# A change to a kernel

A Trainium2 kernel in raw Bass. Each change is traced through the code before it is run; then its result is given, and at the end why.

## The inputs

The reference program's inputs, by name, type and shape:

~~~text
L0_attn_x: float32 [4, 512, 128]
L0_attn_ln1_g: float32 [128]
L0_attn_ln1_b: float32 [128]
L0_attn_ln2_g: float32 [128]
L0_attn_ln2_b: float32 [128]
L0_attn_tm_mix_k: float32 [128]
L0_attn_tm_mix_v: float32 [128]
L0_attn_tm_mix_r: float32 [128]
L0_attn_time_decay: float32 [128]
L0_attn_time_first: float32 [128]
L0_attn_wk: float32 [128, 128]
L0_attn_wv: float32 [128, 128]
L0_attn_wr: float32 [128, 128]
L0_attn_wo: float32 [128, 128]
L0_attn_cm_mix_k: float32 [128]
L0_attn_cm_mix_r: float32 [128]
L0_attn_cwk: float32 [128, 512]
L0_attn_cwv: float32 [512, 128]
L0_attn_cwr: float32 [128, 128]
L0_ffn_w_router: float32 [16, 128]
L0_ffn_gate_up_proj: float32 [16, 128, 512]
L0_ffn_down_proj: float32 [16, 256, 128]
L0_ffn_w_gate: float32 [256, 128]
L0_ffn_w_up: float32 [256, 128]
L0_ffn_w_down: float32 [128, 256]
~~~

## The kernel

This version passes the check below. Parts that the changes do not touch are left out, as marked.

~~~python
from contextlib import ExitStack
import concourse.bass as bass
from concourse import mybir
ALU = mybir.AluOpType
ACT = mybir.ActivationFunctionType
AX = mybir.AxisListType
F32 = mybir.dt.float32
BF16 = mybir.dt.bfloat16
I32 = mybir.dt.int32
P = 128
EPS = 1e-5
ROUND = float(2 ** 23)
LOWEST = -1e38
def macaron_kernel(nc, t_in, out):
    x_in = t_in["L0_attn_x"]
    NB, T, D = x_in.shape
    assert D == P and T % P == 0
    J = T // P
    NT = NB * J
    E, _, F2 = t_in["L0_ffn_gate_up_proj"].shape
    FM = F2 // 2
    FC = FM // P
    FS = t_in["L0_ffn_w_gate"].shape[0]
    SC = FS // P
    CF = t_in["L0_attn_cwk"].shape[1]
    CC = CF // P
    NBLK = NT + E - 1
    WMIX = ("k", "v", "r")
    KD = 2
    ctx = ExitStack()
    with ctx:
        def sb(name, shape, dt=F32):
            return ctx.enter_context(nc.sbuf_tensor(name, shape, dt))
        def sem(name):
            return ctx.enter_context(nc.semaphore(name))
        bank = [ctx.enter_context(nc.psum_tensor(f"bank{i}", [P, 512], F32)) for i in range(8)]
        slots_dram = nc.dram_tensor("slots_dram", [NBLK * P, D], F32, kind="Internal").ap()
        moe_dram = nc.dram_tensor("moe_dram", [NBLK * P, D], F32, kind="Internal").ap()
        gate_up = sb("gate_up", [P, E, F2])
        down = sb("down", [P, E, FC, D])
        w_gate_raw = sb("w_gate_raw", [P, SC, D])
        w_up_raw = sb("w_up_raw", [P, SC, D])
        w_down_raw = sb("w_down_raw", [P, FS])
        w_router_raw = sb("w_router_raw", [E, D])
        w_gateT = sb("w_gateT", [P, SC, P])
        w_upT = sb("w_upT", [P, SC, P])
        w_downT = sb("w_downT", [P, SC, D])
        w_routerT = sb("w_routerT", [P, E])
        w_tm = {m: sb(f"w{m}", [P, D]) for m in WMIX}
        w_now = {m: sb(f"w{m}_now", [P, D]) for m in WMIX}
        w_prev = {m: sb(f"w{m}_prev", [P, D]) for m in WMIX}
        wo = sb("wo", [P, D])
        cwk = sb("cwk", [P, CF])
        cwr = sb("cwr", [P, D])
        cwv = sb("cwv", [P, CC, D])
        VEC = ["ln1_g", "ln1_b", "ln2_g", "ln2_b", "tm_mix_k", "tm_mix_v", "tm_mix_r",
               "time_decay", "time_first", "cm_mix_k", "cm_mix_r"]
        vec = {v: sb(v, [P, 1]) for v in VEC}
        one_minus = sb("one_minus", [P, 3])
        decay_exp = sb("decay_exp", [P, 1])
        decay = sb("decay", [P, 1])
        decay_row = sb("decay_row", [P, T])
        ident = sb("ident", [P, P])
        before = sb("before", [P, P], BF16)
        ones = sb("ones", [P, P], BF16)
        rank = sb("rank", [P, E])
        carry = sb("carry", [P, E, NT])
        block_no = sb("block_no", [1, NBLK])
        half_neg = sb("half_neg", [P, 2 * NT])
        ones_row = sb("ones_row", [P, E])
        zero_rows = sb("zero_rows", [P, 8 * D])
        X = sb("X", [P, NT, D])
        xn = sb("xn", [P, NT, D])
        xs = sb("xs", [P, NT, D])
        xnT = sb("xnT", [P, NB, T])
        yg = xs
        stats = sb("stats", [P, NT, 6])
        mv = sb("mv", [P, NT, 2])
        veps = sb("veps", [P, 2 * NT])
        rstd = sb("rstd", [P, 2 * NT])
        best = sb("best", [P, NT])
        th_score = sb("th_score", [P, NT])
        score = sb("score", [P, NT])
        is_best = sb("is_best", [P, NT, E])
        ranked = sb("ranked", [P, NT, E])
        top_rank = sb("top_rank", [P, NT])
        onehot = sb("onehot", [P, NT, E], BF16)
        count = sb("count", [P, E])
        blocks_f = sb("blocks_f", [P, E])
        blocks = sb("blocks", [P, E])
        block_end = sb("block_end", [P, E + 1])
        steps = sb("steps", [P, E, NT])
        tile_start = sb("tile_start", [P, E, NT])
        slot_all = sb("slot_all", [P, NT, E])
        slot_sel = sb("slot_sel", [P, NT, E])
        slot_f = sb("slot_f", [P, NT])
        slot = sb("slot", [P, NT], I32)
        past = sb("past", [1, NBLK, E - 1])
        block_expert_f = sb("block_expert_f", [1, NBLK])
        block_expert = sb("block_expert", [1, NBLK], I32)
        sg = [sb(f"sg{c}", [P, T]) for c in range(SC)]
        act = [sb(f"act{c}", [P, T]) for c in range(SC)]
        NXB = 4
        xb = [sb(f"xb{i}", [P, D]) for i in range(NXB)]
        xbT = [sb(f"xbT{i}", [P, P]) for i in range(2)]
        mg = [sb(f"mg{i}", [P, FM]) for i in range(2)]
        ma = [sb(f"ma{i}", [P, FM]) for i in range(2)]
        maT = [sb(f"maT{i}", [P, FC, P]) for i in range(2)]
        yb = [sb(f"yb{i}", [P, D]) for i in range(NXB)]
        def tiles(ap, b):
            return ap[:, J * b:J * b + J, :]
        def flat(ap, b):
            return ap[:, J * b:J * b + J, :].rearrange("p t d -> p (t d)")
        def two(name, shape):
            return [sb(f"{name}{i}", shape) for i in range(2)]
        a_stats = two("a_stats", [P, J, 6])
        a_mv = two("a_mv", [P, J, 2])
        a_veps = two("a_veps", [P, 2 * J])
        a_rstd = two("a_rstd", [P, 2 * J])
        h1 = [tiles(xn, i) for i in range(2)]
        a_in = [tiles(xn, 2 + i) for i in range(2)]
        x2 = [xnT[:, i, :].rearrange("p (t d) -> p t d", d=D) for i in range(2)]
        h2 = [xnT[:, 2 + i, :].rearrange("p (t d) -> p t d", d=D) for i in range(2)]
        dh = sg
        kk = [zero_rows[:, 0:T], zero_rows[:, T:2 * T], act[0], act[1]]
        h1T = two("h1T", [P, T + 1])
        peak = two("peak", [P, T + 1])
        d_now = two("d_now", [P, T])
        d_old = two("d_old", [P, T])
        d_out = two("d_out", [P, T])
        d_neg = two("d_neg", [P, T])
        d_pos = d_out
        e2b, e1b, e2, e1 = d_now, d_old, d_neg, d_pos
# ... lines 134 to 150 left out
        s_wsh = sem("s_wsh")
        s_wmoe = sem("s_wmoe")
        s_watt = sem("s_watt")
        s_zero_set = sem("s_zero_set")
# ... lines 155 to 174 left out
        s_slot = sem("s_slot")
        s_bexp = sem("s_bexp")
        s_scat = sem("s_scat")
        s_sgu = sem("s_sgu")
# ... lines 179 to 181 left out
        s_sres = sem("s_sres")
        s_xb = [sem(f"s_xb{i}") for i in range(NXB)]
        s_xbTp = sem("s_xbTp")
        s_xbT = sem("s_xbT")
        s_mgu = sem("s_mgu")
        s_mg = sem("s_mg")
        s_ma = sem("s_ma")
        s_maTp = sem("s_maTp")
        s_maT = sem("s_maT")
        s_my = sem("s_my")
        s_yb = sem("s_yb")
        s_yst = [sem(f"s_yst{i}") for i in range(NXB)]
        s_yg = [sem(f"s_yg{b}") for b in range(NB)]
        s_x1 = sem("s_x1")
        s_out = sem("s_out")
        ATT = ["a_stats", "a_mv", "a_veps", "a_rstd", "a_norm", "h1Tp", "h1T", "k", "v", "r", "th_r", "peak",
               "d_now", "d_out", "d_old", "d_neg", "d_pos", "e2b", "e1b", "e2", "e1", "kv", "aa", "bb",
               "num_new", "num_old", "den_old", "den", "num", "rden", "wkv", "rw", "wo", "x2", "c_stats",
               "c_mv", "c_veps", "c_rstd", "h2", "h2Tp", "h2T", "dh", "mix_k", "mix_r", "cwk", "pos_kk",
               "kk_d", "kk_g", "rr", "th_rr", "cwv", "x12", "rcv", "x_att"]
        sa = {n: sem("s_" + n + "_a") for n in ATT}
        s_edge = sem("s_edge")
        s_omix = sem("s_omix")
        s_wmix = sem("s_wmix")
        s_dexp = sem("s_dexp")
        s_prep = sem("s_prep")
        x_dram = x_in.rearrange("b (t p) d -> b p t d", p=P)
        out_dram = out.rearrange("b (t p) d -> b p t d", p=P)
        block = ctx.enter_context(nc.Block())
        @block.sync
        def _(sp):
            for b in range(NB):
                sp.dma_start(tiles(X, b), x_dram[b]).then_inc(s_x[b], 16)
                if b == 0:
                    sp.dma_start(w_router_raw[:, :], t_in["L0_ffn_w_router"]).then_inc(s_wsh, 16)
                    sp.dma_start(w_gate_raw[:, :, :], t_in["L0_ffn_w_gate"].rearrange(
                        "(c p) d -> p c d", p=P)).then_inc(s_wsh, 16)
                    sp.dma_start(w_up_raw[:, :, :], t_in["L0_ffn_w_up"].rearrange(
                        "(c p) d -> p c d", p=P)).then_inc(s_wsh, 16)
                    sp.dma_start(w_down_raw[:, :], t_in["L0_ffn_w_down"]).then_inc(s_wsh, 16)
            sp.wait_ge(s_zero_set, 1)
            q = 0
            while q < NBLK * P:
                n = min(8 * P, NBLK * P - q)
                sp.dma_start(slots_dram[q:q + n, :].rearrange("(p r) d -> p (r d)", p=P),
                             zero_rows[:, :n // P * D]).then_inc(s_zeroed, 16)
                q += n
            for e in range(0, E, 4):
                sp.dma_start(gate_up[:, e:e + 4, :], t_in["L0_ffn_gate_up_proj"][e:e + 4].rearrange(
                    "e h f -> h e f")).then_inc(s_wmoe, 16)
                sp.dma_start(down[:, e:e + 4, :, :], t_in["L0_ffn_down_proj"][e:e + 4].rearrange(
                    "e (c p) d -> p e c d", p=P)).then_inc(s_wmoe, 16)
            for v in VEC:
                sp.dma_start(vec[v][:, :], t_in["L0_attn_" + v].rearrange("(p a) -> p a", a=1)
                             ).then_inc(s_watt, 16)
            for m in WMIX:
                sp.dma_start(w_tm[m][:, :], t_in["L0_attn_w" + m]).then_inc(s_watt, 16)
            sp.dma_start(wo[:, :], t_in["L0_attn_wo"]).then_inc(s_watt, 16)
            sp.dma_start(cwk[:, :], t_in["L0_attn_cwk"]).then_inc(s_watt, 16)
            sp.dma_start(cwr[:, :], t_in["L0_attn_cwr"]).then_inc(s_watt, 16)
            sp.dma_start(cwv[:, :, :], t_in["L0_attn_cwv"].rearrange("(c p) d -> p c d", p=P)
                         ).then_inc(s_watt, 16)
            def load_block(n, i):
                sp.dma_start(xb[n % NXB][:, :], slots_dram[bass.ts(i, P), :]).then_inc(s_xb[n % NXB], 16)
            def run_blocks(v):
                sp.wait_ge(s_scat, 16 * NT * (v + 1))
                o = v * NBLK
                for i in range(NXB):
                    if v:
                        sp.wait_ge(s_xbTp, o + i - NXB + 1)
                    load_block(o + i, i)
                loops = (NBLK - NXB) // NXB
                with sp.Fori(0, loops) as r:
                    for k in range(NXB):
                        sp.wait_ge(s_xbTp, r * NXB + (o + k + 1))
                        load_block(o + k, r * NXB + (NXB + k))
                for i in range(NXB * (loops + 1), NBLK):
                    sp.wait_ge(s_xbTp, o + i - NXB + 1)
                    load_block(o + i, i)
            run_blocks(0)
            run_blocks(1)
            for b in range(NB):
                sp.wait_ge(s_x1, NB + b + 1)
                sp.dma_start(out_dram[b], tiles(X, b)).then_inc(s_out, 16)
            sp.wait_ge(s_out, 16 * NB)
        @block.gpsimd
        def _(g):
            g.memset(zero_rows[:, :], 0.0).then_inc(s_zero_set, 1)
            g.memset(ident[:, :], 0.0).then_inc(s_cmem, 1)
            g.memset(before[:, :], 1.0).then_inc(s_cmem, 1)
            g.memset(carry[:, :, :], 1.0).then_inc(s_cmem, 1)
# ... lines 273 to 280 left out
            g.wait_ge(s_cmem, 3)
            g.affine_select(out=ident[:, :], in_=ident[:, :], compare_op=ALU.not_equal, fill=1.0,
                            base=0, pattern=[[-1, P]], channel_multiplier=1).then_inc(s_const, 1)
            g.affine_select(out=before[:, :], in_=before[:, :], compare_op=ALU.is_gt, fill=0.0,
# ... lines 285 to 288 left out
            def rsqrt_ffn(v):
                for b in range(NB):
                    n = v * NB + b + 1
                    g.wait_ge(s_mv, n)
                    g.tensor_scalar(veps[:, J * b:J * b + J], mv[:, J * b:J * b + J, 1], EPS, None,
                                    ALU.add).then_inc(s_veps, 1)
                    g.wait_ge(s_veps, n)
                    g.tensor_tensor(rstd[:, J * b:J * b + J], veps[:, J * b:J * b + J],
                                    half_neg[:, 0:J], ALU.pow).then_inc(s_rstd, 1)
            def scatter(v):
                if v == 0:
                    g.wait_ge(s_zeroed, 16 * ((NBLK + 7) // 8))
                g.wait_ge(s_slot, v + 1)
                for b in range(NB):
                    g.wait_ge(s_xs, v * NB + b + 1)
                    for t in range(J * b, J * b + J):
                        g.indirect_dma_start(
                            out=slots_dram, out_offset=bass.IndirectOffsetOnAxis(ap=slot[:, t:t + 1], axis=0),
                            in_=xs[:, t, :], in_offset=None).then_inc(s_scat, 16)
            def gather(v):
                for k in range(NXB):
                    g.wait_ge(s_yst[k], 16 * len([i for i in range((v + 1) * NBLK) if i % NXB == k]))
                for t in range(NT):
                    g.indirect_dma_start(
                        out=yg[:, t, :], out_offset=None, in_=moe_dram,
                        in_offset=bass.IndirectOffsetOnAxis(ap=slot[:, t:t + 1], axis=0)
                    ).then_inc(s_yg[t // J], 16)
            def rwkv():
                def rstd_in(b):
                    i, n = b % 2, b + 1
                    g.wait_ge(sa["a_mv"], n)
                    g.tensor_scalar(a_veps[i][:, 0:J], a_mv[i][:, :, 1], EPS, None, ALU.add)
                    g.tensor_scalar(a_veps[i][:, J:2 * J], a_mv[i][:, :, 1], 1.0 + EPS, EPS * EPS,
                                    ALU.mult, ALU.add).then_inc(sa["a_veps"], 1)
                    g.wait_ge(sa["a_veps"], n)
                    if b >= 2:
                        g.wait_ge(sa["a_norm"], b - 1)
                    g.tensor_tensor(a_rstd[i][:, :], a_veps[i][:, :], half_neg[:, 0:2 * J], ALU.pow
                                    ).then_inc(sa["a_rstd"], 1)
                def rstd_mid(b):
                    i, n = b % 2, b + 1
                    g.wait_ge(sa["c_mv"], n)
                    g.tensor_scalar(c_veps[i][:, :], c_mv[i][:, :, 1], EPS, None, ALU.add
                                    ).then_inc(sa["c_veps"], 1)
                    g.wait_ge(sa["c_veps"], n)
                    if b >= 2:
                        g.wait_ge(sa["h2"], b - 1)
                    g.tensor_tensor(c_rstd[i][:, :], c_veps[i][:, :], half_neg[:, 0:J], ALU.pow
                                    ).then_inc(sa["c_rstd"], 1)
                def differences(b):
# ... lines 339 to 345 left out
                    if b >= 2:
                        g.wait_ge(sa["num_new"], b - 1)
                    g.tensor_scalar(d_neg[i][:, :], d_out[i][:, :], 0.0, None, ALU.min
                                    ).then_inc(sa["d_neg"], 1)
                    g.wait_ge(sa["d_neg"], n)
                    g.tensor_tensor(d_pos[i][:, :], d_out[i][:, :], d_neg[i][:, :], ALU.subtract
                                    ).then_inc(sa["d_pos"], 1)
                def change(b):
                    i, n = b % 2, b + 1
                    g.wait_ge(sa["h2T"], n)
                    if b >= 2:
                        g.wait_ge(sa["mix_r"], b - 1)
                    g.tensor_tensor(dh[i][:, :], h2T[i][:, 1:T + 1], h2T[i][:, 0:T], ALU.subtract
                                    ).then_inc(sa["dh"], 1)
# ... lines 360 to 376 left out
                def squares(b):
                    n = b + 1
                    for c in range(CC - KD, CC):
                        g.wait_ge(sa["pos_kk"], CC * b + c + 1)
                        g.tensor_tensor(kk[c][:, :], kk[c][:, :], kk[c][:, :], ALU.mult
                                        ).then_inc(sa["kk_g"], 1)
                def two_inputs(b):
                    i, n = b % 2, b + 1
                    g.wait_ge(sa["x2"], n)
                    g.tensor_tensor(flat(X, b), flat(X, b), x2[i][:, :, :].rearrange("p t d -> p (t d)"),
                                    ALU.add).then_inc(sa["x12"], 1)
# ... lines 388 to 413 left out
            gather(1)
        @block.scalar
        def _(a):
            a.wait_ge(s_wtp, 1)
            a.copy(w_gateT[:, :, :].rearrange("p c f -> p (c f)"), bank[2][:, 0:FS])
            a.copy(w_upT[:, :, :].rearrange("p c f -> p (c f)"), bank[3][:, 0:FS])
            a.copy(w_downT[:, :, :].rearrange("p c d -> p (c d)"), bank[4][:, 0:SC * D])
            a.copy(w_routerT[:, :], bank[5][:, 0:E]).then_inc(s_wt, 1)
            def ffn_front(v):
                for b in range(NB):
                    a.wait_ge(s_xnTp, v * NB + b + 1)
                    a.copy(xnT[:, b, :], bank[b % 2][:, :]).then_inc(s_xnT, 1)
                a.wait_ge(s_best, v + 1)
                a.activation(th_score[:, :], best[:, :], ACT.Tanh, scale=0.5).then_inc(s_thsc, 1)
                for b in range(NB):
                    if b == 0:
                        a.wait_ge(s_score, v + 1)
                    if v:
                        a.wait_ge(s_x1, NB * v)
                    for t in range(J * b, J * b + J):
                        i = a.activation(xs[:, t, :], xn[:, t, :], ACT.Copy, scale=score[:, t:t + 1])
                    i.then_inc(s_xs, 1)
                for b in range(NB):
                    for c in range(SC):
                        n = (v * NB + b) * SC + c
                        a.wait_ge(s_sgu, n + 1)
                        if n >= SC:
                            a.wait_ge(s_sact, n + 1 - SC)
                        a.activation(sg[c][:, :], bank[2 + 2 * c][:, :], ACT.Silu).then_inc(s_ssilu, 1)
            def moe(v):
                def silu(i, k):
                    n = v * NBLK + i
                    a.wait_ge(s_mgu, n + 1)
                    if not isinstance(i, int) or n >= 2:
                        a.wait_ge(s_ma, n - 1)
                    a.activation(mg[k % 2][:, :], bank[2 + k % 2][:, 0:FM], ACT.Silu).then_inc(s_mg, 1)
                def turn(i, k):
                    n = v * NBLK + i
                    a.wait_ge(s_maTp, n + 1)
                    if not isinstance(i, int) or n >= 2:
                        a.wait_ge(s_my, n - 1)
                    a.copy(maT[k % 2][:, :, :].rearrange("p c f -> p (c f)"),
                           bank[4 + k % 2][:, 0:FM]).then_inc(s_maT, 1)
                def store(i, k):
                    a.wait_ge(s_yb, v * NBLK + i + 1)
                    a.dma_start(moe_dram[bass.ts(i, P), :], yb[k % NXB][:, :]
                                ).then_inc(s_yst[k % NXB], 16)
                o = v * NBLK
                LAG = 3
                for i in range(LAG + 1):
                    silu(i, o + i)
                    if i:
                        turn(i - 1, o + i - 1)
                store(0, o)
                first = LAG + 1
                loops = (NBLK - first) // NXB
                with a.Fori(0, loops) as r:
                    for k in range(NXB):
                        i = r * NXB + (first + k)
                        silu(i, o + first + k)
                        turn(i - 1, o + first + k - 1)
                        store(i - LAG, o + first + k - LAG)
                for i in range(first + loops * NXB, NBLK + LAG):
                    if i < NBLK:
                        silu(i, o + i)
                    if i <= NBLK:
                        turn(i - 1, o + i - 1)
                    store(i - LAG, o + i - LAG)
            def rwkv():
                def exp_row(b, name, out_, in_, scale=1.0, bias=0.0):
                    a.activation(out_[b % 2][:, :], in_[b % 2][:, :], ACT.Exp, scale=scale, bias=bias
                                 ).then_inc(sa[name], 1)
                def turned_in(b):
                    i, n = b % 2, b + 1
                    a.wait_ge(sa["h1Tp"], n)
                    if b == 0:
                        a.wait_ge(s_watt, 16 * (len(VEC) + 7))
                        a.wait_ge(s_edge, 1)
                    if b >= 2:
                        a.wait_ge(sa["r"], b - 1)
                    a.activation(h1T[i][:, 1:T + 1], bank[0][:, :], ACT.Identity,
                                 scale=vec["ln1_g"][:, 0:1], bias=vec["ln1_b"][:, 0:1]
                                 ).then_inc(sa["h1T"], 1)
                def turned_mid(b):
                    i, n = b % 2, b + 1
                    a.wait_ge(sa["h2Tp"], n)
                    if b >= 2:
                        a.wait_ge(sa["mix_r"], b - 1)
                    a.activation(h2T[i][:, 1:T + 1], bank[5][:, :], ACT.Identity,
                                 scale=vec["ln2_g"][:, 0:1], bias=vec["ln2_b"][:, 0:1]
                                 ).then_inc(sa["h2T"], 1)
                def state_exps(b):
                    n = b + 1
                    a.wait_ge(sa["d_now"], n)
                    if b >= 2:
                        a.wait_ge(sa["bb"], b - 1)
                    exp_row(b, "e2b", e2b, d_now)
                    a.wait_ge(sa["d_old"], n)
                    if b == 0:
                        a.wait_ge(s_prep, 1)
                    exp_row(b, "e1b", e1b, d_old, bias=decay[:, 0:1])
# ... lines 515 to 527 left out
                def relus(b):
                    for c in range(CC):
                        a.wait_ge(sa["cwk"], CC * b + c + 1)
                        if b >= 1:
                            a.wait_ge(sa["cwv"], b)
                        a.activation(kk[c][:, :], bank[6 + c % 2][:, :], ACT.Relu
                                     ).then_inc(sa["pos_kk"], 1)
                def gate(b):
                    a.wait_ge(sa["rr"], b + 1)
                    if b >= 2:
                        a.wait_ge(sa["rcv"], b - 1)
                    a.activation(th_rr[b % 2][:, :], bank[4][:, :], ACT.Tanh, scale=0.5
                                 ).then_inc(sa["th_rr"], 1)
# ... lines 541 to 559 left out
        def _(d):
# ... lines 561 to 573 left out
            def scale_ffn(v, b):
                d.wait_ge(s_rstd, v * NB + b + 1)
                for t in range(J * b, J * b + J):
                    i = d.tensor_scalar(xn[:, t, :], X[:, t, :], mv[:, t, 0:1], rstd[:, t:t + 1],
                                        ALU.subtract, ALU.mult)
                i.then_inc(s_xn, 1)
            def route(v):
                c = [v * 12]
                def done(ins):
                    c[0] += 1
                    ins.then_inc(s_rt, 1)
                    d.wait_ge(s_rt, c[0])
# ... lines 586 to 595 left out
                                top_rank[:, :].unsqueeze(2).to_broadcast([P, NT, E]),
                                ALU.is_equal).then_inc(s_onehot, 1)
                d.wait_ge(s_thsc, v + 1)
                d.tensor_scalar(score[:, :], th_score[:, :], 1.0, 0.5, ALU.add, ALU.mult
                                ).then_inc(s_score, 1)
                total = bank[6][:, 0:NT * E].rearrange("p (t e) -> p e t", e=E)
                d.wait_ge(s_count, v + 1)
                done(d.tensor_reduce(count[:, :], total, AX.X, ALU.add))
                done(d.tensor_scalar(blocks_f[:, :], count[:, :], (P - 1) / 2.0, 1.0 / P, ALU.add,
                                     ALU.mult))
                done(d.tensor_scalar(blocks[:, :], blocks_f[:, :], ROUND, -ROUND, ALU.add, ALU.add))
                done(d.tensor_tensor_scan(block_end[:, 1:E + 1], ones_row[:, :], blocks[:, :], 0.0,
                                          ALU.mult, ALU.add))
                d.tensor_copy(steps[:, :, 1:NT], total[:, :, 0:NT - 1])
                done(d.tensor_scalar(steps[:, :, 0], block_end[:, 0:E], float(P), None, ALU.mult))
                done(d.tensor_tensor_scan(tile_start[:, :, :].rearrange("p e t -> p (e t)"),
                                          carry[:, :, :].rearrange("p e t -> p (e t)"),
                                          steps[:, :, :].rearrange("p e t -> p (e t)"), 0.0,
                                          ALU.mult, ALU.add))
                done(d.tensor_tensor(slot_all[:, :, :],
                                     tile_start[:, :, :].rearrange("p e t -> p t e"),
                                     bank[5][:, 0:NT * E].rearrange("p (t e) -> p t e", e=E), ALU.add))
                done(d.tensor_tensor(slot_sel[:, :, :], slot_all[:, :, :], onehot[:, :, :], ALU.mult))
                done(d.tensor_reduce(slot_f[:, :], slot_sel[:, :, :], AX.X, ALU.add))
                d.tensor_copy(slot[:, :], slot_f[:, :]).then_inc(s_slot, 1)
                assert c[0] == 12 * (v + 1), c
                d.tensor_tensor(past[:, :, :],
                                block_no[:, :].unsqueeze(2).to_broadcast([1, NBLK, E - 1]),
                                block_end[0:1, 1:E].unsqueeze(1).to_broadcast([1, NBLK, E - 1]),
                                ALU.is_ge).then_inc(s_bexp, 1)
                d.wait_ge(s_bexp, 3 * v + 1)
                d.tensor_reduce(block_expert_f[:, :], past[:, :, :], AX.X, ALU.add).then_inc(s_bexp, 1)
                d.wait_ge(s_bexp, 3 * v + 2)
                d.tensor_copy(block_expert[:, :], block_expert_f[:, :]).then_inc(s_bexp, 1)
            def shared(v):
                def act_chunk(b, c):
                    n = (v * NB + b) * SC + c
                    d.wait_ge(s_ssilu, n + 1)
                    if n >= SC:
                        d.wait_ge(s_sdn, v * NB + b)
                    d.tensor_tensor(act[c][:, :], sg[c][:, :], bank[3 + 2 * c][:, :], ALU.mult
                                    ).then_inc(s_sact, 1)
                def residual(b):
                    d.wait_ge(s_sdn, v * NB + b + 1)
                    d.scalar_tensor_tensor(out=flat(X, b), in0=bank[6][:, :], scalar=0.5,
                                           in1=flat(X, b), op0=ALU.mult, op1=ALU.add
                                           ).then_inc(s_sres, 1)
                for b in range(NB):
                    act_chunk(b, 0)
                    if b:
                        residual(b - 1)
                    act_chunk(b, 1)
                residual(NB - 1)
            def moe(v):
                def xT(i, k):
                    n = v * NBLK + i
                    d.wait_ge(s_xbTp, n + 1)
                    if not isinstance(i, int) or n >= 2:
                        d.wait_ge(s_mgu, n - 1)
                    d.tensor_copy(xbT[k % 2][:, :], bank[k % 2][:, 0:P]
                                  ).then_inc(s_xbT, 1)
                def gate(i, k):
                    n = v * NBLK + i
                    d.wait_ge(s_mg, n + 1)
                    if not isinstance(i, int) or n >= 2:
                        d.wait_ge(s_maTp, n - 1)
                    d.tensor_tensor(ma[k % 2][:, :], mg[k % 2][:, :], bank[2 + k % 2][:, FM:2 * FM],
                                    ALU.mult).then_inc(s_ma, 1)
                def y(i, k):
                    n = v * NBLK + i
                    d.wait_ge(s_my, n + 1)
                    if n >= NXB:
                        d.wait_ge(s_yst[k % NXB], 16 * (n // NXB))
                    d.tensor_scalar(yb[k % NXB][:, :], bank[6 + k % 2][:, 0:P], 0.5,
                                    None, ALU.mult).then_inc(s_yb, 1)
                o = v * NBLK
                def slot(i):
                    if i + 2 < NBLK:
                        xT(i + 2, o + i + 2)
                    if 0 <= i < NBLK:
                        gate(i, o + i)
                    if i >= 2:
                        y(i - 2, o + i - 2)
                first = NXB + 2
                loops = (NBLK - 2 - first) // NXB
                for i in range(-2, first):
                    slot(i)
                with d.Fori(0, loops) as r:
                    for k in range(NXB):
                        i = r * NXB + (first + k)
                        n = o + first + k
                        xT(i + 2, n + 2)
                        gate(i, n)
                        d.wait_ge(s_my, i + (o - 1))
                        d.wait_ge(s_yst[(n - 2) % NXB], r * 16 + 16 * ((n - 2) // NXB))
                        d.tensor_scalar(yb[(n - 2) % NXB][:, :], bank[6 + n % 2][:, 0:P], 0.5,
                                        None, ALU.mult).then_inc(s_yb, 1)
                for i in range(first + loops * NXB, NBLK + 2):
                    slot(i)
            def ffn(v):
                for b in range(NB):
                    norm_ffn(v, b)
                    if b:
                        scale_ffn(v, b - 1)
                scale_ffn(v, NB - 1)
                route(v)
                shared(v)
                moe(v)
            def add_moe(v):
                for b in range(NB):
                    d.wait_ge(s_yg[b], 16 * J * (v + 1))
                    d.tensor_tensor(flat(X, b), flat(X, b), flat(yg, b), ALU.add).then_inc(s_x1, 1)
            def prepare():
                d.wait_ge(s_watt, 16 * (len(VEC) + 7))
                for j, m in enumerate(WMIX):
                    i = d.tensor_scalar(one_minus[:, j:j + 1], vec["tm_mix_" + m][:, :], -1.0, 1.0,
                                        ALU.mult, ALU.add)
                i.then_inc(s_omix, 1)
                d.wait_ge(s_omix, 1)
                for j, m in enumerate(WMIX):
                    d.tensor_scalar(w_now[m][:, :], w_tm[m][:, :], vec["tm_mix_" + m][:, 0:1], None, ALU.mult)
                    i = d.tensor_scalar(w_prev[m][:, :], w_tm[m][:, :], one_minus[:, j:j + 1], None, ALU.mult)
                i.then_inc(s_wmix, 1)
            def prepare_decay():
                d.wait_ge(s_dexp, 1)
                d.tensor_scalar(decay[:, :], decay_exp[:, :], -1.0, None, ALU.mult).then_inc(s_prep, 1)
                d.wait_ge(s_prep, 1)
                d.tensor_copy(decay_row[:, :], decay[:, 0:1].to_broadcast([P, T])).then_inc(s_prep, 1)
                d.wait_ge(s_prep, 2)
            def rwkv():
                def wait(name, n):
                    if n > 0:
                        d.wait_ge(sa[name], n)
# ... lines 729 to 758 left out
                def norm_in(b):
                    i, n = b % 2, b + 1
                    d.wait_ge(sa["a_rstd"], n)
                    wait("h1Tp", b - 1)
                    for j in range(J):
                        d.tensor_scalar(h1[i][:, j, :], X[:, J * b + j, :], a_mv[i][:, j, 0:1],
                                        a_rstd[i][:, J + j:J + j + 1], ALU.subtract, ALU.mult)
                        m = d.tensor_scalar(a_in[i][:, j, :], X[:, J * b + j, :], a_mv[i][:, j, 0:1],
                                            a_rstd[i][:, j:j + 1], ALU.subtract, ALU.mult)
                    m.then_inc(sa["a_norm"], 1)
                def norm_mid(b):
                    i, n = b % 2, b + 1
                    d.wait_ge(sa["c_rstd"], n)
                    wait("h2Tp", b - 1)
                    for j in range(J):
                        m = d.tensor_scalar(h2[i][:, j, :], x2[i][:, j, :], c_mv[i][:, j, 0:1],
                                            c_rstd[i][:, j:j + 1], ALU.subtract, ALU.mult)
                    m.then_inc(sa["h2"], 1)
# ... lines 777 to 821 left out
                def squares(b):
                    for c in range(KD):
                        d.wait_ge(sa["pos_kk"], CC * b + c + 1)
                        d.tensor_tensor(kk[c][:, :], kk[c][:, :], kk[c][:, :], ALU.mult
                                        ).then_inc(sa["kk_d"], 1)
# ... lines 827 to 881 left out
        def _(t):
            t.wait_ge(s_const, 9)
            t.wait_ge(s_wsh, 64)
            for c in range(SC):
                t.transpose(bank[2][:, c * P:c * P + P], w_gate_raw[:, c, :], ident[:, :])
                t.transpose(bank[3][:, c * P:c * P + P], w_up_raw[:, c, :], ident[:, :])
                t.transpose(bank[4][:, c * P:c * P + P], w_down_raw[:, c * P:c * P + P], ident[:, :])
            t.transpose(bank[5][:, 0:E], w_router_raw[:, :], ident[0:E, 0:E]).then_inc(s_wtp, 1)
            def front(v):
                def turn(b):
                    t.wait_ge(s_xn, v * NB + b + 1)
                    if v * NB + b >= 2:
                        t.wait_ge(s_xnT, v * NB + b - 1)
                    for j in range(J):
                        m = t.transpose(bank[b % 2][:, j * P:j * P + P], xn[:, J * b + j, :], ident[:, :])
                    m.then_inc(s_xnTp, 1)
                def router(b):
                    t.wait_ge(s_xnT, v * NB + b + 1)
                    if v == 0 and b == 0:
                        t.wait_ge(s_wt, 1)
                    for j in range(J):
                        k = J * b + j
                        m = t.matmul(bank[7][:, k * E:k * E + E], xnT[:, b, j * P:j * P + P],
                                     w_routerT[:, :], start=True, stop=True)
                    m.then_inc(s_logit, 1)
                if v:
                    t.wait_ge(s_xbT, v * NBLK)
                for b in range(NB):
                    turn(b)
                    if b:
                        router(b - 1)
                router(NB - 1)
            def count_tokens(v):
                t.wait_ge(s_onehot, v + 1)
                oh = onehot[:, :, :].rearrange("p t e -> p (t e)")
                t.matmul(bank[6][:, 0:NT * E], ones[:, :], oh, start=True, stop=True)
                t.matmul(bank[5][:, 0:NT * E], before[:, :], oh, start=True, stop=True
                         ).then_inc(s_count, 1)
            def shared(v):
                def gate_up_chunk(b, c):
                    n = (v * NB + b) * SC + c
                    if n >= SC:
                        t.wait_ge(s_sact, n + 1 - SC)
                    t.matmul(bank[2 + 2 * c][:, :], w_gateT[:, c, :], xnT[:, b, :], start=True, stop=True)
                    t.matmul(bank[3 + 2 * c][:, :], w_upT[:, c, :], xnT[:, b, :], start=True, stop=True
                             ).then_inc(s_sgu, 1)
                def down_tiles(b):
                    t.wait_ge(s_sact, (v * NB + b + 1) * SC)
                    if v * NB + b:
                        t.wait_ge(s_sres, v * NB + b)
                    for j in range(J):
                        for c in range(SC):
                            m = t.matmul(bank[6][:, j * P:j * P + P], act[c][:, j * P:j * P + P],
                                         w_downT[:, c, :], start=(c == 0), stop=(c == SC - 1))
                    m.then_inc(s_sdn, 1)
                for b in range(NB):
                    gate_up_chunk(b, 0)
                    if b == 0:
                        count_tokens(v)
                        t.wait_ge(s_slot, v + 1)
                    gate_up_chunk(b, 1)
                    if b:
                        down_tiles(b - 1)
                down_tiles(NB - 1)
            def moe(v):
                def turn_x(i, k):
                    n = v * NBLK + i
                    kb = k % NXB
                    t.wait_ge(s_xb[kb], 16 * (n // NXB + 1))
                    if n >= 2:
                        t.wait_ge(s_xbT, n - 1)
                    t.transpose(bank[k % 2][:, 0:P], xb[kb][:, :], ident[:, :]
                                ).then_inc(s_xbTp, 1)
                def gate_up_block(i, k, e):
                    n = v * NBLK + i
                    t.wait_ge(s_xbT, n + 1)
                    if not isinstance(i, int) or n >= 2:
                        t.wait_ge(s_ma, n - 1)
                    t.matmul(bank[2 + k % 2][:, :], xbT[k % 2][:, :], gate_up[:, e, :],
                             start=True, stop=True).then_inc(s_mgu, 1)
                def turn_a(i, k):
                    n = v * NBLK + i
                    t.wait_ge(s_ma, n + 1)
                    if not isinstance(i, int) or n >= 2:
                        t.wait_ge(s_maT, n - 1)
                    for c in range(FC):
                        m = t.transpose(bank[4 + k % 2][:, c * P:c * P + P], ma[k % 2][:, c * P:c * P + P], ident[:, :])
                    m.then_inc(s_maTp, 1)
                def down_block(i, k, e):
                    n = v * NBLK + i
                    t.wait_ge(s_maT, n + 1)
                    if not isinstance(i, int) or n >= 2:
                        t.wait_ge(s_yb, n - 1)
                    for c in range(FC):
                        m = t.matmul(bank[6 + k % 2][:, 0:P], maT[k % 2][:, c, :],
                                     down[:, e, c, :], start=(c == 0), stop=(c == FC - 1))
                    m.then_inc(s_my, 1)
                def expert(i):
                    return t.value_load(block_expert[0:1, bass.ds(i, 1)], min_val=0, max_val=E - 1)
                t.wait_ge(s_bexp, 3 * v + 3)
                t.wait_ge(s_sres, (v + 1) * NB)
                if v == 0:
                    t.wait_ge(s_wmoe, 16 * 2 * (E // 4))
                o = v * NBLK
                def slot_static(i):
                    if 0 <= i + 2 < NBLK:
                        turn_x(i + 2, o + i + 2)
                    if 0 <= i + 1 < NBLK:
                        gate_up_block(i + 1, o + i + 1, expert(i + 1))
                    if 0 <= i < NBLK:
                        turn_a(i, o + i)
                    if 0 <= i - 1 < NBLK:
                        down_block(i - 1, o + i - 1, expert(i - 1))
                FIRST = 3
                full = (NBLK - 2 - FIRST) // NXB * NXB
                for i in range(-2, FIRST):
                    slot_static(i)
                with t.Fori(0, full // NXB) as r:
                    for k in range(NXB):
                        i = r * NXB + (FIRST + k)
                        ahead = o + FIRST + k + 2
                        t.wait_ge(s_xb[ahead % NXB], r * 16 + 16 * (ahead // NXB + 1))
                        t.wait_ge(s_xbT, i + (o + 1))
                        t.transpose(bank[ahead % 2][:, 0:P],
                                    xb[ahead % NXB][:, :], ident[:, :]).then_inc(s_xbTp, 1)
                        gate_up_block(i + 1, ahead - 1, expert(i + 1))
                        turn_a(i, ahead - 2)
                        down_block(i - 1, ahead - 3, expert(i - 1))
                for i in range(FIRST + full, NBLK + 1):
                    slot_static(i)
            def ffn(v):
                front(v)
                shared(v)
                moe(v)
            def rwkv():
                def wait(name, n):
                    if n > 0:
                        t.wait_ge(sa[name], n)
                def turn(b, bank_, src, name):
                    for j in range(J):
                        m = t.transpose(bank_[:, j * P:j * P + P], src[b % 2][:, j, :], ident[:, :])
                    m.then_inc(sa[name], 1)
                def turn_in(b):
                    t.wait_ge(sa["a_norm"], b + 1)
                    wait("h1T", b)
                    turn(b, bank[0], h1, "h1Tp")
                def turn_mid(b):
                    t.wait_ge(sa["h2"], b + 1)
                    wait("rcv", b)
                    turn(b, bank[5], h2, "h2Tp")
                def kvr(b):
                    i = b % 2
                    t.wait_ge(sa["h1T"], b + 1)
                    if b == 0:
                        t.wait_ge(s_wmix, 1)
                        t.wait_ge(s_yb, NBLK)
                    for m, bk, free in (("k", 1, "d_out"), ("v", 2, "num_new"), ("r", 3, "th_r")):
                        wait(free, b)
                        t.matmul(bank[bk][:, :], w_now[m][:, :], h1T[i][:, 1:T + 1], start=True, stop=False)
                        t.matmul(bank[bk][:, :], w_prev[m][:, :], h1T[i][:, 0:T], start=False, stop=True
                                 ).then_inc(sa[m], 1)
                def channel(b):
                    i = b % 2
# ... lines 1045 to 1063 left out
                def project(b):
                    t.wait_ge(sa["rw"], b + 1)
                    wait("th_rr", b)
                    for j in range(J):
                        m = t.matmul(bank[4][:, j * P:j * P + P], rw[b % 2][:, j * P:j * P + P], wo[:, :],
                                     start=True, stop=True)
                    m.then_inc(sa["wo"], 1)
# ... lines 1071 to 1084 left out
_INS = ["L0_attn_x", "L0_attn_ln1_g", "L0_attn_ln1_b", "L0_attn_ln2_g", "L0_attn_ln2_b",
        "L0_attn_tm_mix_k", "L0_attn_tm_mix_v", "L0_attn_tm_mix_r", "L0_attn_time_decay",
        "L0_attn_time_first", "L0_attn_wk", "L0_attn_wv", "L0_attn_wr", "L0_attn_wo",
        "L0_attn_cm_mix_k", "L0_attn_cm_mix_r", "L0_attn_cwk", "L0_attn_cwv", "L0_attn_cwr",
        "L0_ffn_w_router", "L0_ffn_gate_up_proj", "L0_ffn_down_proj", "L0_ffn_w_gate",
        "L0_ffn_w_up", "L0_ffn_w_down"]
def kernel(**inputs):
    import numpy as _np
    import concourse.bacc as _bacc
    from concourse import mybir as _mybir
    from concourse.bass_utils import run_bass_kernel_spmd as _run
    nc = _bacc.Bacc("TRN2", target_bir_lowering=False, num_devices=1)
    arrays, args = {}, {}
    for name in _INS:
        a = _np.ascontiguousarray(inputs[name])
        arrays[f"in_{name}_dram"] = a
        args[name] = nc.dram_tensor(f"in_{name}_dram", a.shape, _mybir.dt.from_np(a.dtype),
                                    kind="ExternalInput").ap()
    shape = inputs["L0_attn_x"].shape
    out = nc.dram_tensor("out_0_dram", shape, _mybir.dt.float32, kind="ExternalOutput").ap()
    macaron_kernel(nc, args, out)
    r = _run(nc, [arrays], core_ids=[0])
    return r.results[0]["out_0_dram"]
~~~

## The check

Each version is built for the chip and then run in the instruction-level simulator with its race detector on. The run must end, and the outputs must be finite and agree with the reference within bounds. A version can fail by a data race, a semaphore race, a deadlock, NaN or inf, wrong values, a read of memory that it has not written, or a refusal by the build. The simulator fills memory that was never written with NaN and refuses most reads of bytes that still belong to an earlier tile.

## Change 1, to the kernel above

~~~diff
--- before.py
+++ after.py
@@ -36,8 +36,9 @@
         bank = [ctx.enter_context(nc.psum_tensor(f"bank{i}", [P, 512], F32)) for i in range(8)]
         slots_dram = nc.dram_tensor("slots_dram", [NBLK * P, D], F32, kind="Internal").ap()
         moe_dram = nc.dram_tensor("moe_dram", [NBLK * P, D], F32, kind="Internal").ap()
-        gate_up = sb("gate_up", [P, E, F2])
-        down = sb("down", [P, E, FC, D])
+        ROW = F2 + FC * D
+        experts = sb("experts", [P, E * ROW])
+        experts_e = experts[:, :].rearrange("p (e w) -> p e w", e=E)
         w_gate_raw = sb("w_gate_raw", [P, SC, D])
         w_up_raw = sb("w_up_raw", [P, SC, D])
         w_down_raw = sb("w_down_raw", [P, FS])
@@ -97,7 +98,7 @@
         slot = sb("slot", [P, NT], I32)
         past = sb("past", [1, NBLK, E - 1])
         block_expert_f = sb("block_expert_f", [1, NBLK])
-        block_expert = sb("block_expert", [1, NBLK], I32)
+        block_row = sb("block_row", [1, NBLK], I32)
         sg = [sb(f"sg{c}", [P, T]) for c in range(SC)]
         act = [sb(f"act{c}", [P, T]) for c in range(SC)]
         NXB = 4
@@ -227,10 +228,12 @@
                              zero_rows[:, :n // P * D]).then_inc(s_zeroed, 16)
                 q += n
             for e in range(0, E, 4):
-                sp.dma_start(gate_up[:, e:e + 4, :], t_in["L0_ffn_gate_up_proj"][e:e + 4].rearrange(
+                sp.dma_start(experts_e[:, e:e + 4, 0:F2], t_in["L0_ffn_gate_up_proj"][e:e + 4].rearrange(
                     "e h f -> h e f")).then_inc(s_wmoe, 16)
-                sp.dma_start(down[:, e:e + 4, :, :], t_in["L0_ffn_down_proj"][e:e + 4].rearrange(
-                    "e (c p) d -> p e c d", p=P)).then_inc(s_wmoe, 16)
+                for i in range(e, e + 4):
+                    sp.dma_start(experts_e[:, i, F2:ROW].rearrange("p (c d) -> p c d", c=FC),
+                                 t_in["L0_ffn_down_proj"][i].rearrange("(c p) d -> p c d", p=P)
+                                 ).then_inc(s_wmoe, 16)
             for v in VEC:
                 sp.dma_start(vec[v][:, :], t_in["L0_attn_" + v].rearrange("(p a) -> p a", a=1)
                              ).then_inc(s_watt, 16)
@@ -444,14 +447,10 @@
                 def silu(i, k):
                     n = v * NBLK + i
                     a.wait_ge(s_mgu, n + 1)
-                    if not isinstance(i, int) or n >= 2:
-                        a.wait_ge(s_ma, n - 1)
                     a.activation(mg[k % 2][:, :], bank[2 + k % 2][:, 0:FM], ACT.Silu).then_inc(s_mg, 1)
                 def turn(i, k):
                     n = v * NBLK + i
                     a.wait_ge(s_maTp, n + 1)
-                    if not isinstance(i, int) or n >= 2:
-                        a.wait_ge(s_my, n - 1)
                     a.copy(maT[k % 2][:, :, :].rearrange("p c f -> p (c f)"),
                            bank[4 + k % 2][:, 0:FM]).then_inc(s_maT, 1)
                 def store(i, k):
@@ -626,7 +625,8 @@
                 d.wait_ge(s_bexp, 3 * v + 1)
                 d.tensor_reduce(block_expert_f[:, :], past[:, :, :], AX.X, ALU.add).then_inc(s_bexp, 1)
                 d.wait_ge(s_bexp, 3 * v + 2)
-                d.tensor_copy(block_expert[:, :], block_expert_f[:, :]).then_inc(s_bexp, 1)
+                d.tensor_scalar(block_row[:, :], block_expert_f[:, :], float(ROW), None, ALU.mult
+                                ).then_inc(s_bexp, 1)
             def shared(v):
                 def act_chunk(b, c):
                     n = (v * NB + b) * SC + c
@@ -650,15 +650,11 @@
                 def xT(i, k):
                     n = v * NBLK + i
                     d.wait_ge(s_xbTp, n + 1)
-                    if not isinstance(i, int) or n >= 2:
-                        d.wait_ge(s_mgu, n - 1)
                     d.tensor_copy(xbT[k % 2][:, :], bank[k % 2][:, 0:P]
                                   ).then_inc(s_xbT, 1)
                 def gate(i, k):
                     n = v * NBLK + i
                     d.wait_ge(s_mg, n + 1)
-                    if not isinstance(i, int) or n >= 2:
-                        d.wait_ge(s_maTp, n - 1)
                     d.tensor_tensor(ma[k % 2][:, :], mg[k % 2][:, :], bank[2 + k % 2][:, FM:2 * FM],
                                     ALU.mult).then_inc(s_ma, 1)
                 def y(i, k):
@@ -944,71 +940,62 @@
                         down_tiles(b - 1)
                 down_tiles(NB - 1)
             def moe(v):
-                def turn_x(i, k):
-                    n = v * NBLK + i
-                    kb = k % NXB
-                    t.wait_ge(s_xb[kb], 16 * (n // NXB + 1))
-                    if n >= 2:
-                        t.wait_ge(s_xbT, n - 1)
-                    t.transpose(bank[k % 2][:, 0:P], xb[kb][:, :], ident[:, :]
-                                ).then_inc(s_xbTp, 1)
-                def gate_up_block(i, k, e):
-                    n = v * NBLK + i
-                    t.wait_ge(s_xbT, n + 1)
-                    if not isinstance(i, int) or n >= 2:
-                        t.wait_ge(s_ma, n - 1)
-                    t.matmul(bank[2 + k % 2][:, :], xbT[k % 2][:, :], gate_up[:, e, :],
+                o = v * NBLK
+                def turn_x(n, landed):
+                    t.wait_ge(s_xb[n % NXB], landed)
+                    t.transpose(bank[n % 2][:, 0:P], xb[n % NXB][:, :], ident[:, :]).then_inc(s_xbTp, 1)
+                def gate_up_block(n, i, row):
+                    t.wait_ge(s_xbT, i + (o + 1))
+                    t.matmul(bank[2 + n % 2][:, :], xbT[n % 2][:, :], experts[:, bass.ds(row, F2)],
                              start=True, stop=True).then_inc(s_mgu, 1)
-                def turn_a(i, k):
-                    n = v * NBLK + i
-                    t.wait_ge(s_ma, n + 1)
-                    if not isinstance(i, int) or n >= 2:
-                        t.wait_ge(s_maT, n - 1)
+                def turn_a(n, i):
+                    t.wait_ge(s_ma, i + (o + 1))
                     for c in range(FC):
-                        m = t.transpose(bank[4 + k % 2][:, c * P:c * P + P], ma[k % 2][:, c * P:c * P + P], ident[:, :])
+                        m = t.transpose(bank[4 + n % 2][:, c * P:c * P + P], ma[n % 2][:, c * P:c * P + P],
+                                        ident[:, :])
                     m.then_inc(s_maTp, 1)
-                def down_block(i, k, e):
-                    n = v * NBLK + i
-                    t.wait_ge(s_maT, n + 1)
-                    if not isinstance(i, int) or n >= 2:
-                        t.wait_ge(s_yb, n - 1)
+                def down_block(n, i, row):
+                    t.wait_ge(s_maT, i + (o + 1))
                     for c in range(FC):
-                        m = t.matmul(bank[6 + k % 2][:, 0:P], maT[k % 2][:, c, :],
-                                     down[:, e, c, :], start=(c == 0), stop=(c == FC - 1))
+                        m = t.matmul(bank[6 + n % 2][:, 0:P], maT[n % 2][:, c, :],
+                                     experts[:, bass.ds(row + (F2 + c * D), D)],
+                                     start=(c == 0), stop=(c == FC - 1))
                     m.then_inc(s_my, 1)
-                def expert(i):
-                    return t.value_load(block_expert[0:1, bass.ds(i, 1)], min_val=0, max_val=E - 1)
+                def rows(i, n):
+                    _, values = nc.values_load_multi_w_load_instructions(
+                        block_row[0:1, bass.ds(i, n)], engines=[mybir.EngineType.PE],
+                        min_val=0, max_val=(E - 1) * ROW)
+                    return values
+                def slot(i):
+                    if i + 2 < NBLK:
+                        turn_x(o + i + 2, 16 * ((o + i + 2) // NXB + 1))
+                    if 0 <= i + 1 < NBLK:
+                        gate_up_block(o + i + 1, i + 1, rows(i + 1, 1)[0])
+                    if 0 <= i < NBLK:
+                        turn_a(o + i, i)
+                    if i == NBLK:
+                        t.wait_ge(s_yb, o + i - 2)
+                    if 0 <= i - 1:
+                        down_block(o + i - 1, i - 1, rows(i - 1, 1)[0])
                 t.wait_ge(s_bexp, 3 * v + 3)
                 t.wait_ge(s_sres, (v + 1) * NB)
                 if v == 0:
-                    t.wait_ge(s_wmoe, 16 * 2 * (E // 4))
-                o = v * NBLK
-                def slot_static(i):
-                    if 0 <= i + 2 < NBLK:
-                        turn_x(i + 2, o + i + 2)
-                    if 0 <= i + 1 < NBLK:
-                        gate_up_block(i + 1, o + i + 1, expert(i + 1))
-                    if 0 <= i < NBLK:
-                        turn_a(i, o + i)
-                    if 0 <= i - 1 < NBLK:
-                        down_block(i - 1, o + i - 1, expert(i - 1))
-                FIRST = 3
-                full = (NBLK - 2 - FIRST) // NXB * NXB
-                for i in range(-2, FIRST):
-                    slot_static(i)
-                with t.Fori(0, full // NXB) as r:
+                    t.wait_ge(s_wmoe, 16 * (E // 4 + E))
+                first = 1
+                loops = (NBLK - 2 - first) // NXB
+                for i in range(-2, first):
+                    slot(i)
+                with t.Fori(0, loops) as r:
+                    row = rows(r * NXB + (first - 1), NXB + 2)
                     for k in range(NXB):
-                        i = r * NXB + (FIRST + k)
-                        ahead = o + FIRST + k + 2
-                        t.wait_ge(s_xb[ahead % NXB], r * 16 + 16 * (ahead // NXB + 1))
-                        t.wait_ge(s_xbT, i + (o + 1))
-                        t.transpose(bank[ahead % 2][:, 0:P],
-                                    xb[ahead % NXB][:, :], ident[:, :]).then_inc(s_xbTp, 1)
-                        gate_up_block(i + 1, ahead - 1, expert(i + 1))
-                        turn_a(i, ahead - 2)
-                        down_block(i - 1, ahead - 3, expert(i - 1))
-                for i in range(FIRST + full, NBLK + 1):
-                    slot_static(i)
+                        i = r * NXB + (first + k)
+                        n = o + first + k
+                        turn_x(n + 2, r * 16 + 16 * ((n + 2) // NXB + 1))
+                        gate_up_block(n + 1, i + 1, row[k + 2])
+                        turn_a(n, i)
+                        down_block(n - 1, i - 1, row[k])
+                for i in range(first + loops * NXB, NBLK + 1):
+                    slot(i)
             def ffn(v):
                 front(v)
                 shared(v)
~~~

### Trace

1. The hunks, in order.
 - `gate_up` and `down` become one tensor `experts` of `[P, E * ROW]`, `ROW = F2 + FC * D`, with a view `experts_e`.
 - `block_expert` becomes `block_row`, I32 `[1, NBLK]`.
 - SP: weight loads go into `experts_e`; the down load becomes one DMA per expert, on `s_wmoe`.
 - ACT `moe`: `silu` loses its `s_ma` wait and `turn` its `s_my` wait.
 - DVE `route`: the last copy becomes a multiply by `ROW`.
 - DVE `moe`: `xT` loses `s_mgu`, `gate` loses `s_maTp`.
 - PE `moe`: rewritten. The waits `s_xbT` (bank 0/1), `s_ma` (bank 2/3), `s_maT` (bank 4/5) and `s_yb` (bank 6/7) for n-1 go; one `s_yb` wait is added at slot NBLK; rows are loaded six at a time; the loop starts at 1 rather than 3.

2. Shapes. `bank[...][:, :]` takes T = 512 columns, so J = 4. The use of `tiles(xn, 2 + i)` fits NB = 4, giving NT = 16. The gate/up matmul fills a 512-column bank, so F2 = 512, FM = 256, FC = 2, ROW = 768. `experts` holds exactly the bytes of the two old tensors, so space does not grow.

3. Weight loads. For each of E/4 groups there are one gate/up DMA and four down DMAs, so `s_wmoe` ends at 16 * (E/4 + E), which is what PE waits for. Expert i has columns i*768 to i*768+511 for gate/up and 512 to 767 of its row for down. Chunk c lands at `F2 + c * D`, as `bass.ds(row + (F2 + c * D), D)` reads it. Dim 0 stays the partition on the SBUF side, and the last dim is contiguous on both sides. All of `experts` is written before the first matmul.

4. Row values. `past` sums E-1 comparisons, so the expert is 0 to E-1 and the product at most (E-1)*768. With NT*E columns in one bank, E is at most 32, so the product is at most 23808; fp32 is exact there, as the Trainium skill states for VectorE below 2^24. The highest access ends at E*768, inside the tensor. The write still raises `s_bexp`, and PE still waits for `3 * v + 3`. In pass 1 the DVE rewrite follows `s_count` from PE matmuls issued after all pass-0 loads, so the old values are no longer needed.

5. Loop indices. `first = 1`, loops = (NBLK-3)//4. At r = 0, `rows(0, 6)` gives blocks 0 to 5; k = 0 is slot 1: gate/up of block 2 uses `row[2]`, down of block 0 uses `row[0]`. k = 3 is slot 4: block 5 with `row[5]`, block 3 with `row[3]`. At r = 1 the base is 4 and slot 5 takes blocks 6 and 4. On the last trip the highest row is 4*loops+1, at most NBLK-2, and turn_x reaches 4*loops+2, at most NBLK-1. Bank parity is unchanged by 4r, and the `s_xb` target grows 16 per trip. The tail starts at 1+4*loops and ends at slot NBLK, whose down is block NBLK-1. Every block has one of each stage.

6. Does the removed PE wait on bank 0/1 leave a collision? turn_x(n) is in slot n-2. Slot n-3 already ran gate_up(n-2), which waits `s_xbT` ≥ n-1, so xT(n-2) has read the bank. Likewise gate_up(n), slot n-1, follows turn_a(n-2), which waits `s_ma` ≥ n-1; DVE's gate comes after silu through `s_mg`, so both readers of bank 2/3 are done. turn_a(n), slot n, follows down(n-2) in slot n-1, which waits `s_maT` ≥ n-1.

7. Is bank 6/7 free for down(n) in slot n+1? Its reader is y(n-2), in DVE slot n after gate(n). The gate_up(n+2) wait proves only xT(n+2), which precedes y(n-2) on DVE, so it is insufficient. turn_a(n+1), just before the down, waits `s_ma` ≥ n+2, raised by gate(n+1) in DVE slot n+1. The Trainium skill describes VectorE as strict FIFO, with the next op starting only after the pipe empties, so y(n-2) has read the bank. For slot NBLK there is no turn_a; the added wait is `s_yb` ≥ o+NBLK-2, exactly y(NBLK-3). In the DVE loop y also comes after `gate(i, n)` and before the next gate, so the order holds there too.

8. SBUF buffers after the removed ACT and DVE waits.
 - `mg`: silu(n) waits for gate_up(n), which PE started after the wait for gate(n-2).
 - `maT`: turn(n) waits for turn_a(n); down(n-2) is earlier on PE. MATMULs complete in program order by the Trainium skill, so its reads are over.
 - `xbT`: xT(n) waits for turn_x(n) in slot n-2; gate_up(n-2) is in slot n-3.
 - `ma`: gate(n) follows silu(n), hence gate_up(n) in slot n-1; turn_a(n-2) is in slot n-2.
 A LDWEIGHTS pulled ahead only reads early, and each weight operand has its producer's wait in front of it, so the early read does not precede the write.

9. Pass boundary. Banks 0/1 were copied out by ACT, as router's `s_xnT` waits show. Banks 2 to 5 were read by ACT and DVE before `s_sact`, awaited in down_tiles; bank 6 by residual, awaited through `s_sres`; bank 7's logits were consumed earlier on DVE (route is partly left out). After pass 0, `kvr` still waits `s_yb` ≥ NBLK, and ACT's last store waits for the same count. The left-out parts of rwkv are not guessed at.

10. Deadlock and semaphores. The added wait needs y(NBLK-3), which needs down(NBLK-3) in PE slot NBLK-2 and gate(NBLK-1) fed by gate_up(NBLK-1) in the same slot: all precede slot NBLK. Waits were otherwise only removed. `s_xb[k]` still has one load in flight per slot, since SP reloads after `s_xbTp`, so different loads cannot meet one target.

11. Builder. `values_load_multi_w_load_instructions` with six PE values keeps six registers live beside the loop's own; the Trainium skill does not say the limit, and nothing printed shows a refusal.

12. The riskiest access is down(n) into bank 6/7 without its own wait; `t.wait_ge(s_ma, i + (o + 1))` in turn_a, plus the special wait at slot NBLK, closes it. No fault was found. The forecast is a pass, with the six-register load the remaining doubt.

Verdict before the run: it passes the check (chance of passing: 86 in 100).

### Result

The version passed the check.

## Why change 1 passed

A near version failed with a data race:

~~~text
PsumBankConflict: PSUM bank conflict (core 0): PE WRITE(bank6) and the earlier DVE READ(bank6) both use PSUM bank 6, partitions 0-31, and nothing orders them: the earlier instruction is DVE instruction #171 and engine PE is only synchronized with DVE instructions through #170.
Prior Instruction I-1382 : DVE TensorScalarPtr wait:S[s_yst0]>=112 out=[dt.float32@yb0_set:[[128, 128], [1, 128]]] in=[dt.float32@bank6_set:[[512, 128], [1, 128]], 0.5] op0=AluOpType.mult reverse0=False op1=AluOpType.bypass reverse1=False apply_transpose=False is_tensor_scalar_addr=False is_scalar_tensor_tensor=False is_tensor_tensor_scan=False negate_second_output=False  update:S[s_yb]++1
[cut]
~~~

From that version to this one:

~~~diff
--- before.py
+++ after.py
@@ -974,4 +974,6 @@
                     if 0 <= i < NBLK:
                         turn_a(o + i, i)
+                    if i == NBLK:
+                        t.wait_ge(s_yb, o + i - 2)
                     if 0 <= i - 1:
                         down_block(o + i - 1, i - 1, rows(i - 1, 1)[0])
~~~

`down_block(n)` no longer waits for `y(n-2)`, the last reader of its bank, `bank[6 + n % 2]`. In every slot but the last, the `turn_a` just before it supplies the order. `turn_a(n+1)` waits `t.wait_ge(s_ma, i + (o + 1))`, met by `gate(n+1)`, which DVE issues after `y(n-2)`.

In slot NBLK there is no `turn_a`. The newest DVE work known to PE is then `gate(NBLK-1)`, and DVE issues `y(NBLK-3)` right after that gate. The added `t.wait_ge(s_yb, o + i - 2)` covers this: y(NBLK-3) raises `s_yb` to o+NBLK-2.

The near version lacks only that wait. Its message shows a DVE read of bank 6 waiting `s_yst0` >= 112 = 16 * 7, so it is y(28). PE is synchronized through #170 and the read is #171. That fits `gate(30)` then `y(28)`, with `down_block(30)` as the PE write; the message does not print the PE instruction, so this pairing is likely. It implies NBLK = 31.

The rule, that a PE write and a DVE read of one bank need an order, comes from the message and from the Trainium skill's PSUM page. That page says such an overlap raises `PSUM_COLLISION` on the chip; not run there. The old kernel had the general `t.wait_ge(s_yb, n - 1)`.

The trace in hindsight. The forecast was right. Step 7 decided it: it named both the `s_ma` order and the special case of slot NBLK.

Step 7 is false in "the next op starting only after the pipe empties": the Trainium skill adds that a next op which is not held starts earlier. The strict FIFO it also cites remains.

Step 10 is false in "Waits were otherwise only removed": the `s_wmoe` target also changed, from 16 * 2 * (E // 4) to 16 * (E // 4 + E), as step 3 had counted.

The pass settles step 11's doubt for the build: the six-value load is accepted. Step 9 rests partly on left-out lines of `route` and `rwkv`; the run passed, but those lines stay unseen.

To carry over. When a bank's own reuse wait is removed because a neighbouring stage implies it, check the drain slots where that neighbour no longer runs, and compare the order of the reader and the signalling instruction on the reader's engine.
